# A change to a kernel

A Trainium2 kernel in raw Bass. Each change is traced through the code before it is run; then its result is given, and at the end why.

## The inputs

From the reference program:

~~~python
kernel_name = 'mk_cond_seq_d2_seqx_r8_5b48ae'
~~~

The reference program's inputs, by name, type and shape:

~~~text
x: float32 [32, 128, 128]
cond_1024: float32 [32, 128]
mask_BxSxSx11_ik0: int32 [32, 128, 128, 11]
L0_cond_W_mod: float32 [128, 768]
L0_cond_b_mod: float32 [768]
L0_cond_W_qkv: float32 [128, 3072]
L0_cond_W_out: float32 [1024, 128]
L0_cond_b_out: float32 [128]
L0_cond_W1: float32 [128, 512]
L0_cond_b1: float32 [512]
L0_cond_W2: float32 [512, 128]
L0_cond_b2: float32 [128]
L1_cond_W_self: float32 [128, 256]
L1_cond_b_self: float32 [128]
L1_cond_w_bias: float32 [11]
L1_cond_b_bias: float32 []
L1_cond_Wq: float32 [2, 128, 128]
L1_cond_bq: float32 [2, 128]
L1_cond_Wk: float32 [2, 128, 128]
L1_cond_bk: float32 [2, 128]
L1_cond_Wout: float32 [2, 16, 8, 128]
L1_cond_bout: float32 [2, 128]
~~~

## The kernel

This version passes the check below. Parts that the changes do not touch are left out, as marked.

~~~python
import numpy as np
import concourse.bass as bass
from concourse import mybir
from contextlib import ExitStack
B, T, D = 32, 128, 128
PAIRS = B // 2
HEADS, DH = 16, 64
INNER = HEADS * DH
CHUNKS = INNER // 128
MLP = 512
MCH = MLP // 128
EPS = 1e-5
QSCALE = DH ** -0.5
NG = 20
L = 11
GH, GD = 16, 8
GSCALE = float(GD) ** -0.5
# ... lines 18 to 23 stand in the diff
ALU = mybir.AluOpType
ACT = mybir.ActivationFunctionType
AX = mybir.AxisListType
class Kept:
    pass
class Programs:
    def __init__(self, sync=None, gpsimd=None, tensor=None, scalar=None, vector=None, **parts):
        self.sync, self.gpsimd, self.tensor, self.scalar, self.vector = sync, gpsimd, tensor, scalar, vector
        self.parts = parts
class Step:
    def __init__(self, half, par):
        self.half, self.par, self.n = half, par, half * 2 + par
def zero_wait(eng, s, value):
    if not isinstance(value, int) or value > 0:
        eng.wait_ge(s, value)
KEPT = 11
def setup_phase(nc, g, a, ctx):
    def sb(name, shape, dt=F32):
        return ctx.enter_context(nc.sbuf_tensor(name, shape, dt))
    def sem(name):
        return ctx.enter_context(nc.semaphore(name))
# ... lines 45 to 54 left out
    rows = sb("rows_sb", [B, ROWS, 128])
# ... lines 56 to 67 left out
    rows_stored = sem("rows_stored")
# ... lines 69 to 97 left out
        for dst, src in kept:
            sp.dma_start(dst, src).then_inc(g.kept_loaded, 16)
    def gpsimd(pool):
        pool.memset(g.ident[:], 0.0).then_inc(ident_steps, 1)
        pool.wait_ge(ident_steps, 1)
        pool.affine_select(out=g.ident[:], in_=g.ident[:], compare_op=ALU.not_equal, fill=1.0, base=0,
                           pattern=[[-1, 128]], channel_multiplier=1).then_inc(ident_steps, 1)
        small = [(b2T[:], a["b2T"]),
                 (b_gate[:], a["b_mod"][ROW_OF * 128:ROW_OF * 128 + 128].partition_broadcast(B)),
                 (b_out[:], a["b_out"].partition_broadcast(B))]
        for dst, src in small:
            pool.dma_start(dst, src).then_inc(small_loaded, 16)
# ... lines 110 to 116 stand in the diff
        for n in ORDER:
            act.wait_ge(wqkv_loaded[n], 16)
            cols = slice(n * SPLIT, (n + 1) * SPLIT)
# ... lines 120 to 157 left out
    def tensor(pe):
        pe.wait_ge(silu_steps, 3)
        pe.wait_ge(wmod_loaded, 16)
        for n, j in enumerate(COL_OF):
            last = pe.matmul(col_ps[:, n, :], w_mod[:, j, :], siluT[:], start=True, stop=True)
        last.then_inc(cols_ready, 1)
        pe.matmul(row_ps[:, 0, :], siluT[:], w_mod[:, ROW_OF, :], start=True, stop=True)
# ... lines 165 to 174 stand in the diff
        return ctx.enter_context(nc.semaphore(name))
    x_in = sb("x_in", [128, 2, D])
    gate = sb("gate_msa", [128, 2, D])
    gate_b = sb("gate_b_out", [128, 2, D])
    x_gb = sb("x_gb", [128, 2, D])
    stats = sb("ln_stats", [128, 2, 6])
    meanvar = sb("ln_meanvar", [128, 2, 2])
    rstd = sb("ln_rstd", [128, 2])
# ... lines 183 to 189 stand in the diff
    v = sb("v", [128, 2, INNER])
    neg_max = sb("neg_max", [128, 2, 8])
    p = sb("p", [128, 2, 8, T])
    p_sum = sb("p_sum", [128, 2, 8])
# ... lines 194 to 200 stand in the diff
    proj_ps = [g.bank[3][:, 512 * n:512 * n + 512] for n in range(2)]
    x_loaded = sem("x_loaded")
    residual_loaded = sem("residual_loaded")
    x1_stored = g.x1_stored
# ... lines 205 to 208 left out
    xhat_ready = sem("xhat_ready")
# ... lines 210 to 215 stand in the diff
    max_ready = sem("max_ready")
    exp_done = sem("exp_done")
    rsum_ready = sem("rsum_ready")
    p_ready = sem("p_ready")
    turn_full = [sem(f"turn_full{n}") for n in range(2)]
    turn_saved = [sem(f"turn_saved{n}") for n in range(2)]
    x1_ready = sem("x1_ready")
    V1, XT, OUT, QK0, QK1, V0 = ((0, 1), 2, 3, (4, 5, 6, 7), (8, 9, 11, 12), (10, 13))
    TASKS = 14
# ... lines 225 to 233 left out
        done = [(j, t) for j in range(-1, i + 1) for t in range(k % 2, TASKS, 2) if in_body(j, t)]
        return sum(1 for task in done if task <= (i, k))
    def wait_saved(eng, i, k):
        eng.wait_ge(proj_saved[k % 2], task_count(i, k))
    def wait_bank(eng, i, k):
        zero_wait(eng, proj_saved[k % 2], task_count(i, k) - 1)
    def more(i, k):
        return not isinstance(i, int) or 0 <= i + k < PAIRS
    def run_bodies(eng, body):
        body(0)
        with eng.Fori(1, PAIRS - 2) as i:
# ... lines 245 to 259 stand in the diff
        def rstd_of(i):
            pool.wait_ge(ln_stats_made, i * 4 + 4)
# ... lines 262 to 296 stand in the diff
            wait_bank(pe, i, XT)
            for b in range(2):
                last = pe.transpose(proj_ps[0][:, b * T:b * T + T], xhat[:, b, :], g.ident[:])
# ... lines 300 to 418 left out
        project_v(-1, V0[1], 0, 1)
# ... lines 420 to 425 stand in the diff
            act.wait_ge(proj_full[k % 2], task_count(i, k))
            act.activation(dst, proj_ps[k % 2], ACT.Copy).then_inc(proj_saved[k % 2], 1)
# ... lines 428 to 435 left out
        def exps(i, unit, first, count):
# ... lines 437 to 439 left out
            for m in range(first, first + count):
                j, e = m // 2, m % 2
                act.activation(p[:, par, m, :], s_ps[par][:, e, j, :], ACT.Exp,
                               bias=neg_max[:, par, 4 * e + j:4 * e + j + 1],
                               accum_out=p_sum[:, par, m:m + 1]).then_inc(exp_done, 1)
        def body(i):
            nxt = more(i, 1)
            save_turned(i, 0)
# ... lines 448 to 453 stand in the diff
            if nxt:
# ... lines 455 to 487 left out
    def vector(dve):
# ... lines 489 to 495 left out
        def ln_apply(i):
            dve.wait_ge(ln_rstd_made, i + 1)
            for b in range(2):
                dve.tensor_scalar(xhat[:, b, :], x_in[:, b, :], meanvar[:, b, 0:1], rstd[:, b:b + 1],
                                  ALU.subtract, ALU.mult).then_inc(xhat_ready, 1)
        def modulate(i):
            dve.tensor_copy(shsc[:], g.modT[:, bass.ds(i * 2 + 2, 2), 0:2]
                            if not isinstance(i, int) else g.modT[:, 2 * i + 2:2 * i + 4, 0:2]
# ... lines 504 to 533 stand in the diff
        def save_oT(i, unit):
            half, b = unit // 2, unit % 2
            dve.wait_ge(turn_full[0], i * 8 + (2 * unit + 2))
            dve.tensor_copy(oT[:, b, 4 * half:4 * half + 4, :].rearrange("p c t -> p (c t)"),
                            t_ps[0]).then_inc(turn_saved[0], 1)
        def residual(i):
# ... lines 540 to 567 stand in the diff
                dve.wait_ge(ln_stats_made, i * 4 + 10)
# ... lines 569 to 583 stand in the diff
        for n in range(2):
# ... lines 585 to 601 left out
        ln_aggregate()
# ... lines 603 to 614 stand in the diff
def step_from(s, k):
    return Step(s.half + (s.par + k) // 2, (s.par + k) % 2)
def more(s, k):
    return not isinstance(s.n, int) or 0 <= s.n + k < PAIRS
def ffn_phase(nc, g, ctx, graph):
    def sb(name, shape, dt=F32):
        return ctx.enter_context(nc.sbuf_tensor(name, shape, dt))
    def sem(name):
        return ctx.enter_context(nc.semaphore(name))
    def sems(name):
        return [sem(f"{name}{n}") for n in range(2)]
    x_in = sb("f_x_in", [128, 2, 2, D])
# ... lines 627 to 636 left out
    xT = sb("f_xT", [128, 2, T])
    xT_hi = sb("f_xT_hi", [128, 2 * T], F32R)
    xT_lo = sb("f_xT_lo", [128, 2 * T], F32R)
# ... lines 640 to 645 left out
    x_loaded, res_loaded = sems("f_x_loaded"), sems("f_res_loaded")
# ... lines 647 to 652 left out
    xhat_ready = sem("f_xhat_ready")
# ... lines 654 to 657 left out
    xT_split = sem("f_xT_split")
# ... lines 659 to 661 left out
    gated = sem("f_gated")
    turned_back = sem("f_turned_back")
    x2_ready = sem("f_x2_ready")
    def run_bodies(eng, body, start_graph):
        for n in range(-1, 4):
            body(Step(n // 2, n % 2))
        with eng.Fori(2, PAIRS // 2 - 2) as r:
            body(Step(r, 0))
            body(Step(r, 1))
        for n in range(PAIRS - 4, PAIRS + 2):
            if n == PAIRS and start_graph:
                start_graph(eng)
            body(Step(n // 2, n % 2))
    def sync(sp):
        def load_x(s):
            sp.dma_start(x_in[:, s.par], g.x1_p[s.n]).then_inc(x_loaded[s.par], 16)
        def body(s):
            if more(s, 4):
                sp.wait_ge(xhat_ready, step_from(s, 2).n * 2 + 2)
                load_x(step_from(s, 4))
# ... lines 682 to 688 stand in the diff
        def load_res(s):
            pool.dma_start(x_res[:, s.par], g.x1_p[s.n]).then_inc(res_loaded[s.par], 16)
        def rstd_of(s):
            pool.wait_ge(meanvar_made, s.n * 2 + 2)
            pool.tensor_tensor(rstd[:], meanvar[:, :, 1], ln_const[:, 0], ALU.add).then_inc(var_eps, 1)
# ... lines 694 to 698 left out
        def body(s):
            if more(s, 2):
                rstd_of(step_from(s, 2))
            if more(s, -2):
                store(step_from(s, -2))
                if more(s, 0):
                    load_res(s)
        if first:
# ... lines 707 to 709 left out
            body(Step(-1, 0))
# ... lines 711 to 717 stand in the diff
            zero_wait(pe, modulated, s.n)
# ... lines 719 to 743 left out
        def body(s):
            if more(s, 0):
                hidden(s, 0)
            if more(s, 1):
                turn(step_from(s, 1))
            if more(s, 0):
                hidden(s, 2)
            if more(s, -2):
                turn_back(step_from(s, -2))
            if more(s, -1):
                output(step_from(s, -1))
# ... lines 755 to 780 left out
        def body(s):
            if more(s, 0):
                gelu(s, 0)
            if more(s, 1):
                modulate(step_from(s, 1))
            if more(s, 0):
                gelu(s, 2)
            if more(s, -1):
                gate(step_from(s, -1))
        run_bodies(act, body, graph.parts["save_first"])
    def vector(dve, first=False):
# ... lines 792 to 799 left out
        def normalise(s):
            dve.wait_ge(rstd_made, s.n + 1)
            for b in range(2):
                dve.tensor_scalar(xhat[:, b, :], x_in[:, s.par, b, :], meanvar[:, b, 0:1], rstd[:, b:b + 1],
                                  ALU.subtract, ALU.mult).then_inc(xhat_ready, 1)
# ... lines 805 to 820 left out
        def body(s):
            if more(s, 2):
                moments(step_from(s, 2))
            if more(s, 1):
                copy_cols(mod_cols, step_from(s, 1), mod_cols_ready)
            if more(s, -1):
                copy_cols(gate_cols, step_from(s, -1), gate_cols_ready)
            if more(s, -2):
                residual(step_from(s, -2))
            if more(s, 1):
                split(step_from(s, 1))
            if more(s, 2):
                normalise(step_from(s, 2))
# ... lines 834 to 837 left out
    return Programs(sync=sync, gpsimd=gpsimd, tensor=tensor, scalar=scalar, vector=vector,
                    rstd_first=lambda pool: gpsimd(pool, True), normalise_first=lambda dve: vector(dve, True))
def graph_phase(nc, g, ctx):
    def sb(name, shape, dt=F32):
        return ctx.enter_context(nc.sbuf_tensor(name, shape, dt))
    def sem(name):
        return ctx.enter_context(nc.semaphore(name))
    def sems(name):
        return [sem(f"{name}{n}") for n in range(2)]
    HC = 128 // NG
    KC = HC * NG
# ... lines 849 to 871 stand in the diff
    self_nat = sb("g_self", [128, 2, 2, D])
    self_b = sb("g_self_b", [128, 2, 2, D])
    b_gsum = sb("g_b_sum", [128, D])
    xT = sb("g_xT", [128, 2 * T])
# ... lines 876 to 890 left out
    aff_ps = [g.bank[n][:].rearrange("p (d c) -> p d c", d=2)[:, :, 0:HM]
              .rearrange("p d (h m) -> p d h m", h=GH) for n in range(2)]
    out_ps = [g.bank[n][:, 0:2 * GH * GW].rearrange("p (d h v) -> p d h v", d=2, h=GH) for n in range(2)]
# ... lines 894 to 907 stand in the diff
    self_b_ready = sem("g_self_b_ready")
    kv6_ready = sem("g_kv6_ready")
    misc_full = sems("g_misc_full")
    misc_saved = sems("g_misc_saved")
# ... lines 912 to 916 left out
    exp_done = sem("g_exp_done")
    wT_full = sems("g_wT_full")
    wT_saved = sems("g_wT_saved")
    out_full = sem("g_out_full")
    r_sum_ready = sem("g_r_sum_ready")
    o_ready = sem("g_o_ready")
# ... lines 923 to 935 stand in the diff
        eng.wait_ge(misc_full[k % 2], task_count(s, k))
        return misc_ps[k % 2], misc_saved[k % 2]
    def wait_free(eng, s, k):
        zero_wait(eng, misc_saved[k % 2], task_count(s, k) - 1)
        return misc_ps[k % 2], misc_full[k % 2]
    def run_bodies(eng, body, start=-1):
        for n in range(start, 4):
            body(Step(n // 2, n % 2))
        with eng.Fori(2, PAIRS // 2 - 2) as r:
            body(Step(r, 0))
            body(Step(r, 1))
        for n in range(PAIRS - 4, PAIRS + 1):
# ... lines 948 to 955 stand in the diff
        steps = 1
        for c in range(GCH):
            heads = min(HC, GH - c * HC)
            part = v_mask[:, c * HC:c * HC + heads, :]
            for base, mult, step_h in ((0, 1, -NG), (NG - 1, -1, NG)):
# ... lines 961 to 963 left out
                steps += 1
# ... lines 965 to 976 stand in the diff
                dve.tensor_copy(v_block[:, n, b, :, :, GD],
                                v_mask[:, :, 0].unsqueeze(1).broadcast_to([KC, 2, GH]))
        dve.tensor_scalar(q_bias[:], g.gqk_b[:, 0:2], GSCALE, None, ALU.mult)
        dve.tensor_tensor(b_gsum[:], g.b_gout[:, 0:D], g.b_gout[:, D:2 * D], ALU.add).then_inc(consts_set, 1)
    def sync(sp):
        def load(s):
# ... lines 983 to 1001 stand in the diff
            sp.wait_ge(g.x2_stored[n], 16)
            load(Step(0, n))
        for n in range(2):
# ... lines 1005 to 1011 stand in the diff
            pool.tensor_tensor(k_block[:, s.par, b], g.blockmask[:].rearrange("p (h m) -> p h m", h=GH).unsqueeze(1)
                               .broadcast_to([128, 2, GH, NG]),
                               kT[:, :, b, :].unsqueeze(2).broadcast_to([128, 2, GH, NG]),
                               ALU.mult).then_inc(k_block_ready, 1)
        def sum_outputs(s):
            pool.wait_ge(o_ready, unit_count(s, 1))
            pool.tensor_tensor(o_sum[:], o[:, s.par, :, 0, :], o[:, s.par, :, 1, :],
                               ALU.add).then_inc(o_added, 1)
            pool.wait_ge(o_added, s.n * 2 + 1)
            pool.tensor_tensor(o_sum[:], o_sum[:], self_b[:, s.par], ALU.add).then_inc(o_added, 1)
        def add_output_bias(s):
            zero_wait(pool, o_added, s.n * 2 - 2)
# ... lines 1024 to 1033 stand in the diff
        def load_res(s):
            pool.dma_start(x_res[:, s.par], g.x2_p[s.n]).then_inc(res_loaded[s.par], 16)
        def body(s):
            if more(s, 1):
                block_keys(step_from(s, 1), 0)
                block_keys(step_from(s, 1), 1)
            if more(s, -1):
# ... lines 1041 to 1055 stand in the diff
            pool.wait_ge(g.x2_stored[n], 16)
            load_res(Step(0, n))
        run_bodies(pool, body, 0)
        for n in range(2):
            pool.wait_ge(y_stored[n], PAIRS // 2 * 16)
    def tensor(pe, first=False):
# ... lines 1062 to 1073 left out
        def turn_self(s):
            bank, full = wait_free(pe, s, SELFT)
            for b in range(2):
                last = pe.transpose(bank[:, b * T:b * T + T], self_nat[:, s.par, b, :], g.ident[:])
            last.then_inc(full, 1)
        def keys(s):
            wait_saved(pe, s, SELFT)
            bank, full = wait_free(pe, s, K)
# ... lines 1082 to 1095 stand in the diff
            for d in range(2):
                last = pe.matmul(bank[:, d * 2 * T:d * 2 * T + 2 * T], g.gqk_w[:, d, :],
                                 selfT[:].rearrange("p b t -> p (b t)"), start=True, stop=True)
            last.then_inc(full, 1)
        def values(s, b):
            pe.wait_ge(kv6_ready, s.n + 1)
            bank, full = wait_free(pe, s, V[b])
# ... lines 1103 to 1123 left out
        def weights_v(s, b):
            wait_saved(pe, s, V[b])
            for d in range(2):
                pe.wait_ge(wT_saved[d], unit_count(s, b))
                for c in range(GCH):
                    rows = min(KC, HM - c * KC)
                    heads = slice(c * HC, c * HC + rows // NG)
# ... lines 1131 to 1135 left out
        def body(s):
# ... lines 1137 to 1143 stand in the diff
            if nxt:
# ... lines 1145 to 1162 left out
        if first:
            turn_x(zero)
            self_features(zero)
            turn_self(zero)
            return
# ... lines 1168 to 1181 stand in the diff
        def save_selfT(s):
            src, saved = wait_full(act, s, SELFT)
            act.activation(selfT[:].rearrange("p b t -> p (b t)"), src[:, 0:2 * T], ACT.Copy).then_inc(saved, 1)
        def copy_keys(s):
            wait_saved(act, s, SELFT)
# ... lines 1187 to 1214 left out
        def body(s):
            here, nxt, second = more(s, 0), more(s, 1), more(s, 2)
            if nxt:
                save_k(step_from(s, 1))
            if here:
# ... lines 1220 to 1235 stand in the diff
                save_selfT(step_from(s, 2))
            if nxt:
# ... lines 1238 to 1245 stand in the diff
        run_bodies(act, body)
    def vector(dve, first=False):
        def sum_rows(s):
            dve.wait_ge(x_loaded[s.par], s.half * 16 + 16)
            dve.reduce_sum(row_sum[:], x_in[:, s.par], AX.X).then_inc(summed, 1)
# ... lines 1251 to 1253 left out
        def add_self_terms(s):
            dve.wait_ge(nonzero_ready, s.n + 1)
            dve.wait_ge(q_row_loaded[s.par], s.half * 16 + 16)
            for b in range(2):
                dve.scalar_tensor_tensor(out=self_add[:, b, :], in0=q_row[:, s.par, b, :],
                                         scalar=nonzero[:, b:b + 1], in1=g.b_self[:], op0=ALU.mult,
                                         op1=ALU.add).then_inc(self_add_ready, 1)
        def save_self(s):
            dve.wait_ge(self_add_ready, s.n * 2 + 2)
            zero_wait(dve, self_b_ready, s.n - 1)
# ... lines 1264 to 1284 stand in the diff
                              src[0:KC, 0:2 * GH * GD].rearrange("p (d h v) -> p d h v", d=2, h=GH),
# ... lines 1286 to 1295 stand in the diff
            dve.wait_ge(biased, unit_count(s, b))
            dve.reduce_max(by_head(w_max[:, b]), aff_ps[b], AX.X).then_inc(max_ready, 1)
# ... lines 1298 to 1300 left out
        def invert_sums(s, b):
            dve.wait_ge(out_full, unit_count(s, b))
            dve.reciprocal(r_sum[:, b], out_ps[b][:, :, :, GD]).then_inc(r_sum_ready, 1)
# ... lines 1304 to 1308 left out
        def finish(s):
# ... lines 1310 to 1312 left out
            flat = lambda t: t.rearrange("p b f -> p (b f)")
            dve.scalar_tensor_tensor(out=flat(y[:, s.par]), in0=flat(o_sum[:]), scalar=0.0,
                                     in1=flat(x_res[:, s.par]), op0=ALU.max, op1=ALU.add).then_inc(y_ready, 1)
        def body(s):
            here, nxt, second = more(s, 0), more(s, 1), more(s, 2)
# ... lines 1318 to 1326 stand in the diff
            if second:
# ... lines 1328 to 1345 left out
        if first:
# ... lines 1347 to 1349 left out
            save_self(zero)
            return
# ... lines 1352 to 1358 stand in the diff
        def sb(name, shape, dt=F32):
            return ctx.enter_context(nc.sbuf_tensor(name, shape, dt))
# ... lines 1361 to 1366 left out
        g.x_p, g.x1_p, g.x2_p, g.out_p = of_pairs(a["x"]), of_pairs(x1_d), of_pairs(x2_d), of_pairs(a["out"])
        g.rows_p = g.rows_d.rearrange("(i b) r f -> i b r f", b=2)
        g.adj = a["mask"]
        g.ident = sb("ident", [128, 128])
# ... lines 1371 to 1384 left out
        g.w_bias = sb("w_bias_sb", [128, L])
        g.b_bias = sb("b_bias_sb", [128, 1])
        g.blockmask = sb("blockmask", [128, GH * NG])
        g.kept_loaded = ctx.enter_context(nc.semaphore("kept_loaded"))
# ... lines 1389 to 1402 stand in the diff
                attention.sync(sp)
                ffn.sync(sp)
# ... lines 1405 to 1458 left out
~~~

## The check

Each version is built for the chip and then run in the instruction-level simulator with its race detector on. The run must end, and the outputs must be finite and agree with the reference within bounds. A version can fail by a data race, a semaphore race, a deadlock, NaN or inf, wrong values, a read of memory that it has not written, or a refusal by the build. The simulator fills memory that was never written with NaN and refuses most reads of bytes that still belong to an earlier tile.

## Change 1, to the kernel above

~~~diff
--- before.py
+++ after.py
@@ -18,6 +18,8 @@
 NEG = -9000000000000000.0
 ROWS = 3
 COLS = 6
+BM = 2 * NG
+ROWCH = B * NG // 128
 F32 = mybir.dt.float32
 F32R = mybir.dt.float32r
 I32 = mybir.dt.int32
@@ -110,7 +112,8 @@
     def store_rows(pool):
         pool.wait_ge(g.row_steps, ROWS)
         pool.dma_start(g.rows_d, rows[:]).then_inc(rows_stored, 16)
-        pool.wait_ge(rows_stored, 16)
+    def wait_rows(sp):
+        sp.wait_ge(rows_stored, 16)
     def scalar(act):
         act.wait_ge(cond_loaded, 16)
         act.activation(sigT[:], cT[:], ACT.Exp, scale=-1.0).then_inc(sig_exp, 1)
@@ -165,10 +168,88 @@
         pe.wait_ge(wself_loaded, 16)
         pe.matmul(row_ps[:, 1, :], cT[:], g.w_self[:, 1, :], start=True, stop=True).then_inc(rows_ready, 1)
         pe.wait_ge(ident_steps, 2)
-    return Programs(sync=sync, gpsimd=gpsimd, tensor=tensor, scalar=scalar, store_rows=store_rows,
+    return Programs(sync=sync, gpsimd=gpsimd, tensor=tensor, scalar=scalar, store_rows=store_rows, wait_rows=wait_rows,
                     make_silu=make_silu, save_columns=save_columns, save_rows=save_rows, split=split,
                     split_w1=split_w1)
-def attention_phase(nc, g, ctx, setup, ffn, graph):
+def edge_phase(nc, g, ctx):
+    def sem(name):
+        return ctx.enter_context(nc.semaphore(name))
+    TS = T // PAIRS
+    CELLS = BM + ROWCH * TS
+    raw = g.early[:, 0:CELLS * L].bitcast(I32).rearrange("p (r l) -> p r l", l=L)
+    val = g.early[:, CELLS * L:2 * CELLS * L].rearrange("p (r l) -> p r l", l=L)
+    off = g.early[:, 0:PAIRS * BM]
+    cells_loaded = sem("e_cells_loaded")
+    cells_cast = sem("e_cells_cast")
+    cells_summed = sem("e_cells_summed")
+    cells_weighted = sem("e_cells_weighted")
+    labels_summed = sem("e_labels_summed")
+    sums_turned = sem("e_sums_turned")
+    off_made = sem("e_off_made")
+    adj_p = g.adj.rearrange("(i b) t m l -> i b t m l", b=2)
+    MAIN = 16
+    REST = NG - MAIN
+    LOADS = 1 + ROWCH
+    def sums_of(i, which):
+        at = bass.ds(i * TS, TS) if not isinstance(i, int) else slice(i * TS, i * TS + TS)
+        return g.sums[:, which].rearrange("p (j t) -> p j t", j=CELLS // TS)[:, :, at]
+    def load(sp, i):
+        toks = bass.ds(i * TS, TS) if not isinstance(i, int) else slice(i * TS, i * TS + TS)
+        sp.dma_start(raw[:, 0:BM, :].rearrange("p r l -> p (r l)"),
+                     adj_p[i][:, :, 0:NG, :].rearrange("b t m l -> t b (m l)")).then_inc(cells_loaded, 16)
+        for c in range(ROWCH):
+            dst = raw[:, BM + c * TS:BM + c * TS + TS, :].rearrange("p t l -> p (t l)")
+            rows = g.adj[8 * c:8 * c + 8, 0:MAIN, toks, :] if c < 4 else g.adj[:, MAIN:NG, toks, :]
+            sp.dma_start(dst, rows.rearrange("b m t l -> b m (t l)")).then_inc(cells_loaded, 16)
+    def cast(act, i):
+        act.wait_ge(cells_loaded, i * (16 * LOADS) + 16 * LOADS)
+        zero_wait(act, labels_summed, i)
+        act.activation(val, raw, ACT.Copy).then_inc(cells_cast, 1)
+    def sum_cells(dve, i):
+        dve.wait_ge(cells_cast, i + 1)
+        dve.reduce_sum(sums_of(i, 0), val.rearrange("p (j k) l -> p j k l", k=TS), AX.X).then_inc(cells_summed, 1)
+    def weigh(pool, i):
+        pool.wait_ge(cells_summed, i + 1)
+        pool.tensor_tensor(val, val, g.w_bias[:].unsqueeze(1).broadcast_to([128, CELLS, L]),
+                           ALU.mult).then_inc(cells_weighted, 1)
+    def sum_labels(dve, i):
+        dve.wait_ge(cells_weighted, i + 1)
+        dve.reduce_sum(sums_of(i, 1), val.rearrange("p (j k) l -> p j k l", k=TS), AX.X).then_inc(labels_summed, 1)
+    def wait_raw_free(sp, i):
+        sp.wait_ge(cells_cast, i)
+    def turn_sums(pe):
+        pe.wait_ge(labels_summed, PAIRS)
+        for which in range(2):
+            for c in range(ROWCH):
+                last = pe.transpose(g.bank[which][:, c * T:c * T + T],
+                                    g.sums[:, which, PAIRS * BM + c * T:PAIRS * BM + c * T + T], g.ident[:])
+        last.then_inc(sums_turned, 1)
+    def make_bias(dve):
+        first = slice(0, PAIRS * BM)
+        by_row = lambda t, m: t.rearrange("p (r m) -> p r m", m=m)
+        from_rows = lambda bank: [(by_row(bank[:, 0:4 * T], MAIN), slice(0, MAIN)),
+                                  (by_row(bank[:, 4 * T:5 * T], REST), slice(MAIN, NG))]
+        dve.tensor_scalar(off, g.sums[:, 0, first], 0.0, NEG, ALU.is_le, ALU.mult).then_inc(off_made, 1)
+        dve.wait_ge(off_made, 1)
+        dve.scalar_tensor_tensor(out=off, in0=g.sums[:, 1, first], scalar=g.b_bias[:], in1=off,
+                                 op0=ALU.add, op1=ALU.add).then_inc(off_made, 1)
+        dve.wait_ge(off_made, 2)
+        dve.tensor_copy(g.sums[:, 0, first].rearrange("p (i j k) -> p i j k", i=PAIRS, k=TS),
+                        off.rearrange("p (j i k) -> p i j k", i=PAIRS, k=TS)).then_inc(g.edges_made, 1)
+        dve.wait_ge(g.edges_made, 1)
+        dve.wait_ge(sums_turned, 1)
+        for src, at in from_rows(g.bank[0]):
+            last = dve.tensor_scalar(by_row(off, NG)[:, :, at], src, 0.0, NEG, ALU.is_le, ALU.mult)
+        last.then_inc(off_made, 1)
+        dve.wait_ge(off_made, 3)
+        for src, at in from_rows(g.bank[1]):
+            last = dve.scalar_tensor_tensor(out=by_row(g.sums[:, 1, first], NG)[:, :, at], in0=src,
+                                            scalar=g.b_bias[:], in1=by_row(off, NG)[:, :, at], op0=ALU.add,
+                                            op1=ALU.add)
+        last.then_inc(g.edges_made, 1)
+    return Programs(load=load, wait_raw_free=wait_raw_free, cast=cast, sum_cells=sum_cells, weigh=weigh, sum_labels=sum_labels,
+                    turn_sums=turn_sums, make_bias=make_bias)
+def attention_phase(nc, g, ctx, setup, ffn, graph, edges):
     def sb(name, shape, dt=F32):
         return ctx.enter_context(nc.sbuf_tensor(name, shape, dt))
     def sem(name):
@@ -183,7 +264,6 @@
     ln_const = sb("ln_const", [128, 2, 2])
     xhat = sb("xhat", [128, 2, D])
     shsc = sb("shift_scale", [128, 2, 2])
-    xT = sb("xT_mod", [128, 2, T])
     xT_hi = sb("xT_hi", [128, 2 * T], F32R)
     xT_lo = sb("xT_lo", [128, 2 * T], F32R)
     qk = g.wide[:].rearrange("p (c w b t) -> p c w b t", c=CHUNKS, w=2, b=2)
@@ -194,7 +274,6 @@
     p_rsum = sb("p_rsum", [128, 2, 8])
     pT = sb("pT", [128, 8, T])
     oT = sb("oT", [128, 2, CHUNKS, T])
-    gated = sb("gated", [128, 2, D])
     x1 = sb("x1", [128, 2, D])
     s_ps = [g.bank[n][:].rearrange("p (e j k) -> p e j k", e=2, j=4) for n in range(2)]
     t_ps = [g.bank[2][:, 512 * n:512 * n + 512] for n in range(2)]
@@ -210,6 +289,7 @@
     x_gb_ready = sem("x_gb_ready")
     shsc_ready = sem("shsc_ready")
     xT_split = sem("xT_split")
+    gated = sem("gated")
     proj_full = [sem(f"proj_full{n}") for n in range(2)]
     proj_saved = [sem(f"proj_saved{n}") for n in range(2)]
     scores_ready = sem("scores_ready")
@@ -245,15 +325,34 @@
             body(i)
         body(PAIRS - 2)
         body(PAIRS - 1)
+    def load_x(eng, i):
+        eng.dma_start(x_in[:], g.x_p[i]).then_inc(x_loaded, 16)
+    def load_residual(eng, i):
+        for dst, src in ((x_gb, g.x_p[i]), (gate, g.rows_p[i][:, 0, :].partition_broadcast(128)),
+                         (gate_b, g.rows_p[i][:, 1, :].partition_broadcast(128))):
+            eng.dma_start(dst[:], src).then_inc(residual_loaded, 16)
     def sync(sp):
+        def body(i):
+            if more(i, 2):
+                sp.wait_ge(xhat_ready, i * 2 + 4)
+                load_x(sp, i + 2)
+            if more(i, -1):
+                sp.wait_ge(x1_ready, i)
+                sp.dma_start(g.x1_p[i - 1], x1[:]).then_inc(x1_stored, 16)
+                load_residual(sp, i)
+            if more(i, 1):
+                edges.parts["wait_raw_free"](sp, i + 1)
+                edges.parts["load"](sp, i + 1)
+        load_x(sp, 0)
         setup.sync(sp)
+        sp.wait_ge(xhat_ready, 2)
+        load_x(sp, 1)
+        setup.parts["wait_rows"](sp)
+        load_residual(sp, 0)
+        sp.wait_ge(g.split_ready, 6)
+        edges.parts["load"](sp, 0)
+        run_bodies(sp, body)
     def gpsimd(pool):
-        def load_x(i):
-            pool.dma_start(x_in[:], g.x_p[i]).then_inc(x_loaded, 16)
-        def load_residual(i):
-            for dst, src in ((x_gb, g.x_p[i]), (gate, g.rows_p[i][:, 0, :].partition_broadcast(128)),
-                             (gate_b, g.rows_p[i][:, 1, :].partition_broadcast(128))):
-                pool.dma_start(dst[:], src).then_inc(residual_loaded, 16)
         def add_bias(i):
             pool.wait_ge(residual_loaded, i * 48 + 48)
             pool.tensor_tensor(x_gb[:], x_gb[:], gate_b[:], ALU.add).then_inc(x_gb_ready, 1)
@@ -262,35 +361,41 @@
             pool.tensor_tensor(rstd[:], meanvar[:, :, 1], ln_const[:, 0], ALU.add).then_inc(ln_var_eps, 1)
             pool.wait_ge(ln_var_eps, i + 1)
             pool.tensor_tensor(rstd[:], rstd[:], ln_const[:, 1], ALU.pow).then_inc(ln_rstd_made, 1)
+        def normalise(i, unit):
+            par = unit % 2
+            pool.wait_ge(rsum_ready, i * 4 + (unit + 1))
+            for grp in range(2):
+                heads = slice(4 * grp, 4 * grp + 4)
+                pool.tensor_tensor(p[:, par, heads, :], p[:, par, heads, :],
+                                   p_rsum[:, par, heads].unsqueeze(2).broadcast_to([128, 4, T]),
+                                   ALU.mult).then_inc(p_ready, 1)
         def body(i):
-            if more(i, 2):
-                pool.wait_ge(xhat_ready, i * 2 + 4)
-                load_x(i + 2)
+            normalise(i, 1)
+            edges.parts["weigh"](pool, i)
+            normalise(i, 2)
             if more(i, -1):
-                pool.wait_ge(x1_ready, i)
-                pool.dma_start(g.x1_p[i - 1], x1[:]).then_inc(x1_stored, 16)
-                load_residual(i)
                 pool.wait_ge(x1_stored, i * 16)
                 add_bias(i)
+            normalise(i, 3)
             if more(i, 2):
                 rstd_of(i + 2)
-        load_x(0)
+            if more(i, 1):
+                normalise(i, 4)
         setup.gpsimd(pool)
         pool.memset(ln_const[:, 0], EPS).then_inc(ln_const_set, 1)
         pool.memset(ln_const[:, 1], -0.5).then_inc(ln_const_set, 1)
         pool.wait_ge(ln_const_set, 2)
         rstd_of(0)
-        pool.wait_ge(xhat_ready, 2)
-        load_x(1)
         rstd_of(1)
         setup.parts["store_rows"](pool)
-        load_residual(0)
         add_bias(0)
+        normalise(0, 0)
+        pool.wait_ge(g.kept_loaded, KEPT * 16)
         run_bodies(pool, body)
         graph.parts["mask_values"](pool)
         ffn.parts["rstd_first"](pool)
         pool.wait_ge(x1_ready, PAIRS)
-        pool.dma_start(g.x1_p[PAIRS - 1], x1[:]).then_inc(x1_stored, 16)
+        pool.dma_start(g.x1_p[PAIRS - 1], x1[:]).then_inc(g.x1_last_stored, 16)
     def tensor(pe):
         def turn_x(i):
             pe.wait_ge(xhat_ready, i * 2 + 4)
@@ -420,6 +525,7 @@
         pe.wait_ge(g.kept_loaded, KEPT * 16)
         pe.wait_ge(g.split_ready, 7)
         run_bodies(pe, body)
+        edges.parts["turn_sums"](pe)
         project_out(PAIRS)
     def scalar(act):
         def save(i, k, dst):
@@ -448,6 +554,7 @@
             save_v(i, V1[0], 1, 0)
             save_v(i, V1[1], 1, 1)
             exps(i, 2, 0, 8)
+            edges.parts["cast"](act, i)
             if nxt:
                 save_qk(i, QK0[0])
             save_turned(i, 1)
@@ -504,30 +611,24 @@
                             ).then_inc(shsc_ready, 1)
             dve.wait_ge(shsc_ready, i + 2)
             dve.wait_ge(proj_full[0], task_count(i, XT))
-            for b in range(2):
-                last = dve.tensor_scalar(xT[:, b, :], proj_ps[0][:, b * T:b * T + T], shsc[:, b, 1:2],
+            xT = proj_ps[0][:, 0:2 * T]
+            for b in range(2):
+                last = dve.tensor_scalar(xT[:, b * T:b * T + T], xT[:, b * T:b * T + T], shsc[:, b, 1:2],
                                          shsc[:, b, 0:1], ALU.mult, ALU.add)
             last.then_inc(proj_saved[0], 1)
-            flat = xT[:].rearrange("p b t -> p (b t)")
             wait_saved(dve, i, XT)
-            dve.tensor_copy(xT_hi[:], flat).then_inc(xT_split, 1)
+            dve.tensor_copy(xT_hi[:], xT).then_inc(xT_split, 1)
             dve.wait_ge(xT_split, i * 2 + 3)
-            dve.tensor_tensor(xT_lo[:], flat, xT_hi[:].bitcast(F32), ALU.subtract).then_inc(xT_split, 1)
+            dve.tensor_tensor(xT_lo[:], xT, xT_hi[:].bitcast(F32), ALU.subtract).then_inc(xT_split, 1)
         def row_max(i, unit):
             par = unit % 2
             dve.wait_ge(scores_ready, i * 4 + (unit + 1))
             dve.tensor_reduce(out=neg_max[:, par, :].rearrange("p (e j) -> p e j", e=2), in_=s_ps[par],
                               op=ALU.max, axis=AX.X, negate=True).then_inc(max_ready, 1)
-        def normalise(i, unit, grp):
+        def invert_sums(i, unit):
             par = unit % 2
-            if grp == 0:
-                dve.wait_ge(exp_done, i * 32 + (8 * unit + 8))
-                dve.reciprocal(p_rsum[:, par, :], p_sum[:, par, :]).then_inc(rsum_ready, 1)
-                dve.wait_ge(rsum_ready, i * 4 + (unit + 1))
-            for m in range(4 * grp, 4 * grp + 4):
-                last = dve.tensor_scalar(p[:, par, m, :], p[:, par, m, :], p_rsum[:, par, m:m + 1],
-                                         None, ALU.mult)
-            last.then_inc(p_ready, 1)
+            dve.wait_ge(exp_done, i * 32 + (8 * unit + 8))
+            dve.reciprocal(p_rsum[:, par, :], p_sum[:, par, :]).then_inc(rsum_ready, 1)
         def save_turned(i, unit):
             dve.wait_ge(turn_full[0], i * 8 + (2 * unit + 1))
             dve.tensor_copy(pT[:, 0:4, :].rearrange("p m t -> p (m t)"), t_ps[0]).then_inc(turn_saved[0], 1)
@@ -540,28 +641,29 @@
             flat = lambda t: t[:].rearrange("p b f -> p (b f)")
             dve.wait_ge(x_gb_ready, i)
             dve.wait_ge(proj_full[1], task_count(i, OUT))
-            dve.tensor_tensor(flat(gated), proj_ps[1][:, 0:2 * D], flat(gate),
-                              ALU.mult).then_inc(proj_saved[1], 1)
-            wait_saved(dve, i, OUT)
-            dve.tensor_tensor(flat(x1), flat(gated), flat(x_gb), ALU.add).then_inc(x1_ready, 1)
+            out = proj_ps[1][:, 0:2 * D]
+            dve.tensor_tensor(out, out, flat(gate), ALU.mult).then_inc(gated, 1)
+            dve.wait_ge(gated, i)
+            dve.tensor_tensor(flat(x1), out, flat(x_gb), ALU.add).then_inc(x1_ready, 1)
         def body(i):
             nxt, second_next = more(i, 1), more(i, 2)
             row_max(i, 2)
+            invert_sums(i, 1)
             save_turned(i, 0)
-            normalise(i, 1, 0)
             if nxt:
                 modulate(i)
-            normalise(i, 1, 1)
+            edges.parts["sum_cells"](dve, i)
             if more(i, -1):
                 residual(i)
             save_oT(i, 0)
+            invert_sums(i, 2)
             row_max(i, 3)
             save_turned(i, 1)
-            normalise(i, 2, 0)
-            normalise(i, 2, 1)
+            edges.parts["sum_labels"](dve, i)
             save_oT(i, 1)
             if second_next:
                 ln_moments(i + 2)
+            invert_sums(i, 3)
             if nxt:
                 row_max(i, 4)
             if second_next:
@@ -569,15 +671,11 @@
             save_turned(i, 2)
             if second_next:
                 ln_aggregate()
-            normalise(i, 3, 0)
-            normalise(i, 3, 1)
             save_oT(i, 2)
             if nxt:
                 row_max(i, 5)
+                invert_sums(i, 4)
             save_turned(i, 3)
-            if nxt:
-                normalise(i, 4, 0)
-                normalise(i, 4, 1)
             if second_next:
                 ln_apply(i + 2)
             save_oT(i, 3)
@@ -603,12 +701,12 @@
         part["split"](dve, 5)
         part["split_w1"](dve)
         row_max(0, 0)
-        normalise(0, 0, 0)
         ln_apply(1)
         row_max(0, 1)
-        normalise(0, 0, 1)
+        invert_sums(0, 0)
         run_bodies(dve, body)
         ffn.parts["normalise_first"](dve)
+        edges.parts["make_bias"](dve)
         graph.parts["set_constants"](dve)
         residual(PAIRS)
     return Programs(sync=sync, gpsimd=gpsimd, tensor=tensor, scalar=scalar, vector=vector)
@@ -682,7 +780,8 @@
         sp.wait_ge(g.x1_stored, 2 * 16)
         load_x(Step(0, 0))
         load_x(Step(0, 1))
-        sp.wait_ge(g.x1_stored, PAIRS * 16)
+        sp.wait_ge(g.x1_stored, (PAIRS - 1) * 16)
+        sp.wait_ge(g.x1_last_stored, 16)
         body(Step(-1, 0))
         run_bodies(sp, body, None)
     def gpsimd(pool, first=False):
@@ -711,7 +810,7 @@
             return
         load_res(Step(0, 0))
         load_res(Step(0, 1))
-        run_bodies(pool, body, graph.parts["weigh_first"])
+        run_bodies(pool, body, None)
     def tensor(pe):
         def turn(s):
             pe.wait_ge(xhat_ready, s.n * 2 + 2)
@@ -849,23 +948,9 @@
     GCH = -(-GH // HC)
     HM = GH * NG
     GW = GD + 1
-    BM = 2 * NG
     x_in = sb("g_x_in", [128, 2, 2, D])
     x_res = sb("g_x_res", [128, 2, 2, D])
     q_row = sb("g_q_row", [128, 2, 2, D])
-    a0_raw = sb("g_a0_raw", [128, 2, 2, NG * L], I32)
-    ODD = 64
-    EROWS = ODD + BM
-    LP = (L + 1) // 2
-    a1_raw = g.early[0:EROWS, 0:2 * T * L].bitcast(I32).rearrange("p (n c) -> p n c", n=2)
-    a1_f = sb("g_a1_f", [EROWS, T * L])
-    label_sum = sb("g_label_sum", [EROWS, LP, 2, BM])
-    a0_f = sb("g_a0_f", [128, BM, L])
-    a0_w = sb("g_a0_w", [128, BM, L])
-    cond = sb("g_cond", [128, BM])
-    label = sb("g_label", [128, BM])
-    off = sb("g_off", [128, 2, BM])
-    bias = sb("g_bias", [128, 2, 2, 2, NG])
     row_sum = sb("g_row_sum", [128, 2])
     nonzero = sb("g_nonzero", [128, 2])
     self_add = sb("g_self_add", [128, 2, D])
@@ -894,14 +979,7 @@
     wT_ps = [g.bank[2][:, 512 * n:512 * n + GCH * T] for n in range(2)]
     misc_ps = [g.bank[3][:, 512 * (1 - n):512 * (1 - n) + 512] for n in range(2)]
     x_loaded, res_loaded, q_row_loaded = sems("g_x_loaded"), sems("g_res_loaded"), sems("g_q_row_loaded")
-    a0_loaded, a1_loaded = sems("g_a0_loaded"), sems("g_a1_loaded")
     y_stored = sems("g_y_stored")
-    a0_cast = sem("g_a0_cast")
-    a1_cast = sem("g_a1_cast")
-    weighted = sem("g_weighted")
-    adj_summed = sem("g_adj_summed")
-    off_ready = sem("g_off_ready")
-    bias_ready = sem("g_bias_ready")
     summed = sem("g_summed")
     nonzero_ready = sem("g_nonzero_ready")
     self_add_ready = sem("g_self_add_ready")
@@ -923,13 +1001,11 @@
     o_added = sem("g_o_added")
     y_ready = sem("g_y_ready")
     consts_set = sem("g_consts_set")
-    label_sum_cleared = sem("g_label_sum_cleared")
     mask_steps = sem("g_mask_steps")
-    K, ADJ, Q, XT, V, SELF, SELFT = (0, 1, 2, 3, (4, 6), 5, 7)
-    TASKS = 8
-    AHEAD = {K: 1, ADJ: 1, Q: 1, XT: 2, V[0]: 1, V[1]: 1, SELF: 2, SELFT: 2}
+    K, XT, Q, SELF, V, SELFT = (0, 1, 2, 3, (4, 6), 5)
+    PER_PAIR = (4, 3)
     def task_count(s, k):
-        return (s.n - AHEAD[k] + 1) * (TASKS // 2) + k // 2 + (1 if k % 2 == 0 else 4)
+        return s.n * PER_PAIR[k % 2] + (k // 2 + 1)
     def wait_saved(eng, s, k):
         eng.wait_ge(misc_saved[k % 2], task_count(s, k))
     def wait_full(eng, s, k):
@@ -948,8 +1024,10 @@
             body(Step(n // 2, n % 2))
     def unit_count(s, b):
         return s.n * 2 + (b + 1)
-    adj_p = g.adj.rearrange("(i b) t m l -> i b t m l", b=2)
     zero = Step(0, 0)
+    def bias_at(s, b):
+        at = s.n * BM + b * NG
+        return slice(at, at + NG) if isinstance(s.n, int) else bass.ds(at, NG)
     def mask_values(pool):
         pool.memset(v_mask[:], 1.0).then_inc(mask_steps, 1)
         pool.wait_ge(mask_steps, 1)
@@ -965,12 +1043,7 @@
                 pool.wait_ge(mask_steps, steps)
     def set_constants(dve):
         dve.wait_ge(g.kept_loaded, KEPT * 16)
-        dve.memset(label_sum[:], 0.0).then_inc(label_sum_cleared, 1)
-        dve.wait_ge(label_sum_cleared, 1)
-        for j in range(L):
-            at = slice(j % 2 * ODD, j % 2 * ODD + BM)
-            dve.tensor_scalar(label_sum[at, j // 2, 0], g.ident[at, at], g.w_bias[at, j:j + 1], None, ALU.mult)
-            dve.tensor_copy(label_sum[at, j // 2, 1], g.ident[at, at])
+        dve.wait_ge(g.edges_made, 2)
         dve.wait_ge(mask_steps, 1 + 2 * GCH)
         for n in range(2):
             for b in range(2):
@@ -983,19 +1056,9 @@
             sp.dma_start(x_in[:, s.par], g.x2_p[s.n]).then_inc(x_loaded[s.par], 16)
             sp.dma_start(q_row[:, s.par],
                          g.rows_p[s.n][:, 2, :].partition_broadcast(128)).then_inc(q_row_loaded[s.par], 16)
-            for b in range(2):
-                rows = adj_p[s.n][b, 0:NG].rearrange("m t l -> m (t l)")
-                sp.dma_start(a1_raw[b * NG:b * NG + NG, s.par], rows).then_inc(a1_loaded[s.par], 16)
-                sp.dma_start(a1_raw[ODD + b * NG:ODD + b * NG + NG, s.par, 0:T * L - 1],
-                             rows[:, 1:T * L]).then_inc(a1_loaded[s.par], 16)
-            sp.dma_start(a0_raw[:, s.par],
-                         adj_p[s.n][:, :, 0:NG, :].rearrange("b t m l -> t b (m l)")
-                         ).then_inc(a0_loaded[s.par], 16)
         def body(s):
             if more(s, 4):
                 done = step_from(s, 2)
-                sp.wait_ge(a0_cast, done.n + 1)
-                sp.wait_ge(a1_cast, done.n + 1)
                 sp.wait_ge(self_add_ready, done.n * 2 + 2)
                 load(step_from(s, 4))
         for n in range(2):
@@ -1005,7 +1068,7 @@
             sp.wait_ge(g.x2_stored[n], PAIRS // 2 * 16)
         body(Step(-1, 0))
         run_bodies(sp, body)
-    def gpsimd(pool, first=False):
+    def gpsimd(pool):
         def block_keys(s, b):
             if b == 0:
                 wait_saved(pool, s, K)
@@ -1024,10 +1087,6 @@
             wait_saved(pool, s, SELF)
             pool.tensor_tensor(self_b[:, s.par], self_nat[:, s.par],
                                b_gsum[:].unsqueeze(1).broadcast_to([128, 2, D]), ALU.add).then_inc(self_b_ready, 1)
-        def weigh_labels(s):
-            pool.wait_ge(a0_cast, s.n + 1)
-            pool.tensor_tensor(a0_w[:], a0_f[:], g.w_bias[:].unsqueeze(1).broadcast_to([128, BM, L]),
-                               ALU.mult).then_inc(weighted, 1)
         def store(s):
             pool.wait_ge(y_ready, s.n + 1)
             pool.dma_start(g.out_p[s.n], y[:, s.par]).then_inc(y_stored[s.par], 16)
@@ -1041,15 +1100,10 @@
                 sum_outputs(step_from(s, -1))
             if more(s, 1):
                 add_output_bias(step_from(s, 1))
-            if more(s, 2):
-                weigh_labels(step_from(s, 2))
             if more(s, -1):
                 store(step_from(s, -1))
                 if more(s, 1):
                     load_res(step_from(s, 1))
-        if first:
-            weigh_labels(zero)
-            return
         pool.wait_ge(consts_set, 1)
         body(Step(-1, 1))
         for n in range(2):
@@ -1082,14 +1136,6 @@
             for d in range(2):
                 last = pe.matmul(bank[:, d * BM:d * BM + BM], g.gqk_w[:, 2 + d, :],
                                  selfT[:, :, 0:NG], start=True, stop=True)
-            last.then_inc(full, 1)
-        def sum_edges(s):
-            pe.wait_ge(a1_cast, s.n + 1)
-            bank, full = wait_free(pe, s, ADJ)
-            by_label = a1_f[:].rearrange("p (t l) -> p t l", l=L)
-            for j in range(LP):
-                last = pe.matmul(bank[:, 0:2 * BM], by_label[:, :, 2 * j],
-                                 label_sum[:, j].rearrange("p w r -> p (w r)"), start=(j == 0), stop=(j == LP - 1))
             last.then_inc(full, 1)
         def queries(s):
             bank, full = wait_free(pe, s, Q)
@@ -1137,7 +1183,6 @@
             here, nxt, second = more(s, 0), more(s, 1), more(s, 2)
             if nxt:
                 keys(step_from(s, 1))
-                sum_edges(step_from(s, 1))
             if here:
                 turn_w(s, 0)
                 affinity(s, 1)
@@ -1168,14 +1213,6 @@
         pe.wait_ge(consts_set, 1)
         run_bodies(pe, body)
     def scalar(act, first=False):
-        def cast_queries(s):
-            zero_wait(act, adj_summed, s.n * 2)
-            act.wait_ge(a0_loaded[s.par], s.half * 16 + 16)
-            act.activation(a0_f[:].rearrange("p r l -> p (r l)"), a0_raw[:, s.par].rearrange("p b c -> p (b c)"),
-                           ACT.Copy).then_inc(a0_cast, 1)
-        def cast_keys(s):
-            act.wait_ge(a1_loaded[s.par], s.half * 64 + 64)
-            act.activation(a1_f[:], a1_raw[:, s.par], ACT.Copy).then_inc(a1_cast, 1)
         def save_xT(s):
             src, saved = wait_full(act, s, XT)
             act.activation(xT[:], src[:, 0:2 * T], ACT.Copy).then_inc(saved, 1)
@@ -1220,16 +1257,12 @@
                 save_wT(s, 0)
             if nxt:
                 copy_keys(step_from(s, 1))
-            if second:
-                cast_queries(step_from(s, 2))
             if nxt:
                 save_q(step_from(s, 1))
             if second:
                 save_xT(step_from(s, 2))
             if here:
                 weights(s, 1)
-            if second:
-                cast_keys(step_from(s, 2))
             if here:
                 save_wT(s, 1)
             if second:
@@ -1238,8 +1271,6 @@
                 weights(step_from(s, 1), 0)
         if first:
             save_xT(zero)
-            cast_keys(zero)
-            cast_queries(zero)
             save_selfT(zero)
             return
         act.wait_ge(consts_set, 1)
@@ -1264,21 +1295,6 @@
             src, saved = wait_full(dve, s, SELF)
             dve.tensor_tensor(self_nat[:, s.par], src[:, 0:2 * D].rearrange("p (b f) -> p b f", b=2), self_add[:],
                               ALU.add).then_inc(saved, 1)
-        def edge_sums(s):
-            dve.wait_ge(weighted, s.n + 1)
-            dve.reduce_sum(cond[:], a0_f[:], AX.X).then_inc(adj_summed, 1)
-            dve.reduce_sum(label[:], a0_w[:], AX.X).then_inc(adj_summed, 1)
-        def edge_bias(s):
-            dve.wait_ge(adj_summed, s.n * 2 + 1)
-            dve.tensor_scalar(off[:, 0], cond[:], 0.0, NEG, ALU.is_le, ALU.mult).then_inc(off_ready, 1)
-            src, saved = wait_full(dve, s, ADJ)
-            dve.tensor_scalar(off[:, 1], src[:, BM:2 * BM], 0.0, NEG, ALU.is_le, ALU.mult).then_inc(off_ready, 1)
-            dve.wait_ge(adj_summed, s.n * 2 + 2)
-            dve.wait_ge(off_ready, s.n * 2 + 2)
-            for d, sums in ((0, label[:]), (1, src[:, 0:BM])):
-                dve.scalar_tensor_tensor(out=bias[:, s.par, d].rearrange("p b m -> p (b m)"), in0=sums,
-                                         scalar=g.b_bias[:], in1=off[:, d], op0=ALU.add,
-                                         op1=ALU.add).then_inc(saved if d else bias_ready, 1)
         def save_v(s, b):
             src, saved = wait_full(dve, s, V[b])
             dve.tensor_tensor(v_block[:, s.par, b, :, :, 0:GD],
@@ -1286,10 +1302,9 @@
                               v_mask[:].unsqueeze(1).broadcast_to([KC, 2, GH, GD]), ALU.mult).then_inc(saved, 1)
         def add_bias(s, b):
             dve.wait_ge(aff_full, unit_count(s, b))
-            if b == 0:
-                wait_saved(dve, s, ADJ)
             dve.tensor_tensor(aff_ps[b], aff_ps[b],
-                              bias[:, s.par, :, b, :].unsqueeze(2).broadcast_to([128, 2, GH, NG]),
+                              g.sums[:, :, bias_at(s, b)].unsqueeze(2)
+                              .broadcast_to([128, 2, GH, NG]),
                               ALU.add).then_inc(biased, 1)
         def shift_scores(s, b):
             by_head = lambda t: t.rearrange("p (d h) -> p d h", d=2)
@@ -1318,9 +1333,6 @@
             if more(s, -1):
                 invert_sums(step_from(s, -1), 1)
                 save_out(step_from(s, -1), 1)
-            if nxt:
-                edge_sums(step_from(s, 1))
-                edge_bias(step_from(s, 1))
             if here:
                 add_bias(s, 1)
                 shift_scores(s, 1)
@@ -1352,7 +1364,7 @@
         run_bodies(dve, body)
     return Programs(sync=sync, gpsimd=gpsimd, tensor=tensor, scalar=scalar, vector=vector, mask_values=mask_values,
                     set_constants=set_constants,
-                    weigh_first=lambda pool: gpsimd(pool, True), turn_first=lambda pe: tensor(pe, True),
+                    turn_first=lambda pe: tensor(pe, True),
                     save_first=lambda act: scalar(act, True), self_first=lambda dve: vector(dve, True))
 def build(nc, a):
     with ExitStack() as ctx:
@@ -1389,14 +1401,18 @@
         g.row_steps = ctx.enter_context(nc.semaphore("row_steps"))
         g.split_ready = ctx.enter_context(nc.semaphore("split_ready"))
         g.x1_stored = ctx.enter_context(nc.semaphore("x1_stored"))
+        g.x1_last_stored = ctx.enter_context(nc.semaphore("x1_last_stored"))
         g.x2_stored = [ctx.enter_context(nc.semaphore(f"x2_stored{n}")) for n in range(2)]
         g.early = sb("early", [128, 3 * INNER])
+        g.sums = sb("edge_sums", [128, 2, PAIRS * BM + ROWCH * T])
+        g.edges_made = ctx.enter_context(nc.semaphore("edges_made"))
         g.wide = sb("wide", [128, CHUNKS * 2 * 2 * T])
         g.bank = [ctx.enter_context(nc.psum_tensor(f"banks{n}", [128, 1024], F32)) for n in range(4)]
         setup = setup_phase(nc, g, a, ctx)
+        edges = edge_phase(nc, g, ctx)
         graph = graph_phase(nc, g, ctx)
         ffn = ffn_phase(nc, g, ctx, graph)
-        attention = attention_phase(nc, g, ctx, setup, ffn, graph)
+        attention = attention_phase(nc, g, ctx, setup, ffn, graph, edges)
         with nc.Block() as block:
             @block.sync
             def _(sp):
~~~

### Trace

1. Hunks in order.
 - Constants `BM = 40`, `ROWCH = 5`.
 - `store_rows` loses its wait; `wait_rows` takes it on SP.
 - New `edge_phase`: `raw`, `val`, `off` in `g.early`, `g.sums`, `cells_*`, `labels_summed`, `sums_turned`, `off_made`, banks 0 and 1.
 - SBUF `xT` and `gated` go; `gated` becomes a semaphore.
 - Pair loads and x1 stores move from Pool to SP; the last store signals `x1_last_stored`.
 - Softmax scaling moves from DVE to Pool.
 - `turn_sums`, `cast`, `sum_cells`, `sum_labels`, `make_bias` are hooked in.
 - `modulate` and `residual` work in place in `proj_ps`.
 - FFN waits change; `weigh_first` goes.
 - Graph phase loses its edge buffers, semaphores and ADJ task, is renumbered, and reads `g.sums` in `add_bias`.
 - `build` adds `sums`, `edges_made`, `x1_last_stored`.

2. Edge sizes. `CELLS = 40 + 5*8 = 80`, so `raw` is 880 words, `val` ends at 1760, `off` is 640; `early` has 3072. `g.sums` has 640 + 640 = 1280 columns per half. `sums_of` splits these into j = 10 groups of 128, and pair i takes columns i*8 to i*8+7 in each. Pair 0 takes 0..7, pair 15 takes 120..127. All columns get written. SBUF shrinks on balance: 10240 bytes come in, while `g_a1_f` (5632), `g_a0_raw` (3520), `g_a0_f` and `g_a0_w` (1760 each) and others go.

3. Could the layout be permuted? Chunk c < 4 puts batch 8c+p//16, row p%16 on partition p. After the transpose the column is c*128+p = batch*16+m, which `by_row(..., 16)` reads as [128, 32, 16]. Chunk 4 holds batch*4+(m-16), read with m = 4. Both land at batch*20+m. The query half is permuted from `(j i k)` to `(i j k)`, giving i*40 + b*20 + m, exactly `bias_at`. The layout agrees.

4. Edge handshakes. `load` issues 6 DMAs, 96 counts; `cast` waits `i*96+96`. Pair i+1 is loaded after `wait_raw_free(sp, i + 1)`, so the cast of pair i is done. `cast` waits `labels_summed >= i` before overwriting `val`; `weigh` waits `cells_summed`, `sum_labels` waits `cells_weighted`. First trip 96/0/1/1, middle trip i = 7 768/7/8/8, last trip 1536/15/16/16. Pool waits `kept_loaded` before its first `weigh`. These are closed. What `g.early` holds before `split_ready` 6 stands in omitted lines.

5. Could the DMA shapes be refused? The destination is [128, 440] and the source [128, 2, 220]; element counts agree. The Trainium skill on DMA treats the two sides' dims separately when choosing engines, and mentions copies with the sides split differently. No printed rule refuses it.

6. `make_bias`. `off` is rewritten after `dve.wait_ge(g.edges_made, 1)`, so the copy that reads it has finished. `sums_turned` orders the PE writes of banks 0 and 1 before the DVE reads. The transposes wait `labels_summed` 16. Whether the first FFN `turn` uses bank 0 or 1 is in omitted lines. Each operation has at most one PSUM input, which is legal.

7. Moved SP work. `load_residual(sp, i)` overwrites `gate` and `x_gb` after `x1_ready >= i`, the completion of the reading add. `x1` is rewritten in `residual(i+1)` after `x_gb_ready` i+1, which Pool signals after `x1_stored >= i*16`. The last store is on a separate queue and now has its own semaphore, so the counts do not mix. This holds.

8. Pool `normalise`. Two increments of `p_ready` per unit, as before. `invert_sums(i, 1)` comes before the DVE's `save_turned(i, 0)`, so Pool's first wait in each body can be met; `weigh(i)` needs `cast(i)`, which follows `exps(i, 2, 0, 8)`, fed by `row_max(i, 2)`. No cycle appears here.

9. `modulate` in place. The multiply increments `proj_saved[0]`, and then `xT_hi` and `xT_lo` still read the same PSUM half. Could the PE overwrite it? The next even task after XT = 2 is 4, a QK projection, whose operands are `xT_hi` and `xT_lo`. If it waits for both splits before its first matmul, the reads are finished; that wait is in omitted lines. Unsettled.

10. `residual` in place. Removed: `ALU.mult).then_inc(proj_saved[1], 1)` and `wait_saved(dve, i, OUT)`. Now: `dve.tensor_tensor(out, out, flat(gate), ALU.mult).then_inc(gated, 1)`, `dve.wait_ge(gated, i)`, then the add with `.then_inc(x1_ready, 1)`. `gated` reaches i at `residual(i)`, i = 1..16, so that wait is met. But who now increments `proj_saved[1]` for task OUT?

11. Task OUT = 3 is odd. `task_count` counts finished tasks of its parity; the removed `wait_saved(dve, i, OUT)` waited for `proj_saved[1] >= task_count(i, OUT)` directly after the sole increment, so OUT is counted. ACT's `save` increments `proj_saved[k % 2]` only for its own tasks, and neither of the new DVE instructions increments it. `task_count` is not altered by the diff.

12. Numbers. Let S be the odd tasks saved before OUT of body 1. The PE writes OUT, whose `wait_bank` asks for S and is met. DVE runs `residual(1)`; `proj_saved[1]` stays at S. The next odd task is 5 (`QK0[1]`), and `wait_bank` for it asks `task_count(1, 5) - 1 = S + 1`. ACT can save task 5 only after `proj_full[1]` rises, which needs the PE to pass that wait. No other printed increment exists, so the PE stops. The QK project lines are omitted, but `wait_bank` is the helper that guards a reused half, and every later odd task would ask for at least one count too many.

13. Could body 0 hide it? `residual` runs only under `more(i, -1)`, so body 0 is unaffected and body 1, the first trip of the `Fori`, is the first without the increment. From there PE waits on `proj_saved[1]`, ACT on `proj_full[1]`, and DVE and Pool on the scores that follow.

14. Remaining: graph tasks. Even K, Q, V0, V1 = 0, 2, 4, 6 give 4; odd XT, SELF, SELFT = 1, 3, 5 give 3; `PER_PAIR` fits. `x_loaded` and `q_row_loaded` remain, and reuse of both is guarded by `self_add_ready`, with `nonzero_ready` behind it.

15. Weighing. The possible overlap in step 9 depends on unseen waits. The lost increment of `proj_saved[1]` is on every schedule and stops the second pair. The forecast is a hang.

Verdict before the run: it deadlocks (chance of passing: 7 in 100).

### Result

The version deadlocked.

~~~text
DeadlockException: Deadlock detected!
simulate(): machine quiescent with 21 timeline(s) still parked — deadlock:
  core 0 I-1276: parked on SemWait { wait: SyncWait { sync_type: semaphore, id: 204, ant_name: Some("proj_saved1"), wait_mode: sem_ge_reg, wait_value: None, wait_reg: Some("PE_tmp_1179") }, receive_overhead_ns: 29 }
  core 0 I-3089: parked on SemWait { wait: SyncWait { sync_type: semaphore, id: 202, ant_name: Some("proj_full1"), wait_mode: sem_ge_reg, wait_value: None, wait_reg: Some("Activation_tmp_3054") }, receive_overhead_ns: 8 }
  core 0 I-4031: parked on SemWait { wait: SyncWait { sync_type: semaphore, id: 210, ant_name: Some("turn_full0"), wait_mode: sem_ge_reg, wait_value: None, wait_reg: Some("DVE_tmp_4028") }, receive_overhead_ns: 7 }
  core 0 I-406: parked on SemWait { wait: SyncWait { sync_type: semaphore, id: 208, ant_name: Some("rsum_ready"), wait_mode: sem_ge_reg, wait_value: None, wait_reg: Some("Pool_tmp_403") }, receive_overhead_ns: 35 }
[cut]
~~~

## Trying a fix

Steps 10 to 12 found it: I-1276 (`PE_tmp_1179`) parks on `proj_saved1`, I-3089 (`Activation_tmp_3054`) on `proj_full1`. A repair can restore OUT's count after the last PSUM read; putting the product in `x1`, free after `x_gb_ready`, does so without an extra buffer.

~~~diff
--- before.py
+++ after.py
@@ -290,5 +290,4 @@
     shsc_ready = sem("shsc_ready")
     xT_split = sem("xT_split")
-    gated = sem("gated")
     proj_full = [sem(f"proj_full{n}") for n in range(2)]
     proj_saved = [sem(f"proj_saved{n}") for n in range(2)]
@@ -643,7 +642,7 @@
             dve.wait_ge(proj_full[1], task_count(i, OUT))
             out = proj_ps[1][:, 0:2 * D]
-            dve.tensor_tensor(out, out, flat(gate), ALU.mult).then_inc(gated, 1)
-            dve.wait_ge(gated, i)
-            dve.tensor_tensor(flat(x1), out, flat(x_gb), ALU.add).then_inc(x1_ready, 1)
+            dve.tensor_tensor(flat(x1), out, flat(gate), ALU.mult).then_inc(proj_saved[1], 1)
+            wait_saved(dve, i, OUT)
+            dve.tensor_tensor(flat(x1), flat(x1), flat(x_gb), ALU.add).then_inc(x1_ready, 1)
         def body(i):
             nxt, second_next = more(i, 1), more(i, 2)
~~~

The multiply is now the only PSUM read and its completion supplies the missing count, so the half is released safely. `x1` is written earlier, but still after `x_gb_ready` i, which follows the previous store. No space is added. The remaining risk is a fault that the hang hid: the split reads in `modulate` after `proj_saved[0]` rises, or banks 0 and 1 in the first FFN steps. Both rest on omitted waits; a pass is likely. Chance of passing: 80 in 100.

The patched version passed the check.

The run confirms that the restored increment clears the deadlock and that no second fault showed in the simulator; the patched version was not run on a chip. The patch cures the fault. It gives up the in-place product in `proj_ps[1]`, and the semaphore `gated` with it. `modulate` still raises `proj_saved[0]` before two PSUM reads; that the PE waits for both splits is a guess at omitted lines.

## Why change 1 failed

The deciding rule comes from the code: `task_count` still counts OUT = 3, so `wait_bank` needs exactly one increment for it, after the last read of `proj_ps[1]` unless another wait holds the next writer back. Before the change the multiply was that last read and gave the increment; the add read SBUF. A chip would hang too: the Trainium skill's page "Debugging Trainium Hangs" names unsatisfiable semaphore waits as a cause.

The trace in hindsight. The forecast was right, by the true cause. Steps 10 to 12 decided it.

One clause is false as a reading of the waits, at the end of step 13: "DVE and Pool on the scores that follow". The message shows the DVE parked on `turn_full0` and Pool on `rsum_ready`, neither of them at the wait for scores. Step 12 rested on the omitted QK project lines; the parked PE wait bears out the semaphore, but the message does not name the task.

The doubts in step 4 (`g.early` before `split_ready` 6), step 6 (banks 0 and 1) and step 9 (the `xT` split in PSUM) are not settled by the printed lines. The patched version keeps those lines and passed in the simulator, but the omitted waits behind them remain unseen.

To carry over. When an edit moves or renames the increment on a semaphore that counts tasks by a formula, check that every task the formula counts still has exactly one increment, and that the buffer it frees cannot be overwritten before its last read: either the increment comes after that read, or another wait holds the next writer back.
